# A change to a kernel

A Trainium2 kernel in raw Bass. Each change is traced through the code before it is run; then its result is given, and at the end why.

## The inputs

From the reference program:

~~~python
kernel_name = 'mk_xattn_ffn_d4_seqx_r8_65de11'
~~~

The reference program's inputs, by name, type and shape:

~~~text
x: float32 [2, 256, 512]
ctx_4096: float32 [2, 512, 512]
mask_1x1xSxS2_ff0: float32 [1, 1, 256, 512]
L0_xattn_x1_scale: float32 [1]
L0_xattn_x1_zp: float32 [1]
L0_xattn_x2_scale: float32 [1]
L0_xattn_x2_zp: float32 [1]
L0_ffn_qweight: int32 [8, 512, 16]
L0_ffn_lut4: float32 [512, 16]
L0_ffn_lut8: float32 [512, 256]
L0_ffn_bias: float32 [512]
L1_xattn_Wq_d: float32 [512, 64]
L1_xattn_W_qk: float32 [64, 512]
L1_xattn_Wkv_d: float32 [512, 32]
L1_xattn_Wv_u: float32 [32, 512]
L1_ffn_w_gate: float32 [1376, 512]
L1_ffn_w_up: float32 [1376, 512]
L1_ffn_w_down: float32 [512, 1376]
L1_ffn_s_gate: float32 [1]
L1_ffn_s_up: float32 [1]
L1_ffn_s_down: float32 [1]
L2_xattn_q_proj_w: float32 [4096, 512]
L2_xattn_k_proj_w: float32 [1024, 512]
L2_xattn_v_proj_w: float32 [1024, 512]
L2_xattn_o_proj_w: float32 [512, 4096]
L2_xattn_q_norm_w: float32 [128]
L2_xattn_k_norm_w: float32 [128]
L2_ffn_router_weight: float32 [64, 512]
L2_ffn_router_bias: float32 [64]
L2_ffn_expert_bias: float32 [64, 512]
L3_xattn_conv_w: float32 [1, 2, 7]
L3_xattn_bn_gamma: float32 [1]
L3_xattn_bn_beta: float32 [1]
L3_ffn_Wb: float32 [512, 512]
L3_ffn_bias: float32 [512]
L3_ffn_Wr: float32 [8, 512]
L3_ffn_A: float32 [8, 16, 512]
L3_ffn_Bm: float32 [8, 512, 16]
~~~

## The kernel

This version passes the check below. Parts that the changes do not touch are left out, as marked.

~~~python
from contextlib import ExitStack
import numpy as np
import concourse.bass as bass
from concourse import mybir
F32, BF16, I32, U16, F32R = mybir.dt.float32, mybir.dt.bfloat16, mybir.dt.int32, mybir.dt.uint16, mybir.dt.float32r
ALU = mybir.AluOpType
ACT = mybir.ActivationFunctionType
AX = mybir.AxisListType
P = 128
B, SEQ, D = 2, 256, 512
CTX = 512
TILES = B * SEQ // P
TPB = SEQ // P
KT = D // P
CTILES = B * CTX // P
# ... lines 16 to 19 left out
class Own:
    def __init__(self, engine, semaphore):
        self.engine, self.semaphore, self.count = engine, semaphore, 0
    def __call__(self, instruction):
        instruction.then_inc(self.semaphore, 1)
        self.count += 1
    def wait(self):
        self.engine.wait_ge(self.semaphore, self.count)
class Core:
    def __init__(self, nc, stack):
        self.nc, self.stack, self.norms, self.turned, self.label = nc, stack, 0, 0, ""
        self.used, self.stale = [], []
        sb = self.sbuf
        self.x = sb("x", [P, TILES, D], F32)
        self.xn = sb("xn", [P, TILES, D], F32)
        self.xnT = sb("xnT", [P, KT, TILES * P], F32)
        self.ctxT = sb("ctxT", [P, KT, B * CTX], F32)
        self.ident = sb("ident", [P, P], F32)
        self.ident16 = sb("ident16", [P, P], BF16)
        self.ones = sb("ones", [P, P], F32)
        self.minus_half = sb("minus_half", [P, 8], F32)
        self.stats = sb("stats", [P, TILES, 6], F32)
        self.meanvar = sb("meanvar", [P, TILES, 2], F32)
        self.varep = sb("varep", [P, TILES], F32)
        self.rstd = sb("rstd", [P, TILES], F32)
        bisection_buffers(self)
        self.bank = [stack.enter_context(nc.psum_tensor(f"bank{i}", [P, 512], F32)) for i in range(BANKS)]
        self.vown = Own(nc.vector, self.keep("vector_own"))
        self.pown = Own(nc.gpsimd, self.keep("gpsimd_own"))
        self.aown = Own(nc.scalar, self.keep("scalar_own"))
        self.variance_ready = self.keep("variance_ready")
        self.rstd_ready = self.keep("rstd_ready")
        self.xn_ready = self.keep("xn_ready")
        self.xnT_in_psum = self.keep("xnT_in_psum")
        self.down_psum = self.keep("down_psum")
        self.last_updated = self.keep("last_updated")
        self.down_scale = self.sbuf("down_scale", [P, TILES], F32)
        self.xnT_ready = self.keep("xnT_ready")
        self.x_loaded = self.keep("x_loaded")
        self.tile_variance = self.keep("tile_variance")
        self.tile_rstd = self.keep("tile_rstd")
        self.tile_xn = self.keep("tile_xn")
        self.tile_norms = 0
        self.ctxT_loaded = self.keep("ctxT_loaded")
    def sbuf(self, name, shape, dtype, stack=None, side="left"):
        return (stack or self.stack).enter_context(self.nc.sbuf_tensor(self.label + name, shape, dtype, side=side))
# ... lines 66 to 68 left out
    def begin(self, layer):
        self.label = layer.__name__ + "_"
# ... lines 71 to 74 left out
    def keep(self, name):
        return self.stack.enter_context(self.nc.semaphore(name))
def at(step, per, c):
    i, offset = step
    return per * offset + c if i is None else i * (2 * per) + (per * offset + c)
def after(step, steps=1):
    return step[0], step[1] + steps
def is_start(step):
    return step[0] is None and step[1] == 0
class LoopOwn:
    def __init__(self, engine, semaphore, i, per, base):
        self.engine, self.semaphore, self.i, self.per, self.base, self.count = engine, semaphore, i, per, base, 0
    def __call__(self, instruction):
        instruction.then_inc(self.semaphore, 1)
        self.count += 1
# ... lines 90 to 95 stand in the diff
    def __call__(self, instruction):
        instruction.then_inc(self.semaphore, 1)
        self.count += 1
    def wait(self):
        self.engine.wait_ge(self.semaphore, at(self.step, self.per, self.count))
# ... lines 101 to 103 left out
def norm_statistics(k):
    v = k.nc.vector
    for t in range(TILES):
        k.vown(v.bn_stats(k.stats[:, t, :], k.x[:, t, :]))
    k.vown.wait()
    for t in range(TILES):
        k.vown(v.bn_aggr(k.meanvar[:, t, :], k.stats[:, t, :]))
    k.vown.wait()
    v.tensor_scalar(k.varep[:, :], k.meanvar[:, :, 1], EPS, None, ALU.add).then_inc(k.variance_ready, 1)
def norm_rows(k, n, halves=None):
    v = k.nc.vector
    v.wait_ge(k.rstd_ready, n + 1)
    for t in range(TILES):
        to, source = k.xn[:, t, :], k.x[:, t, :]
        if halves is not None:
# ... lines 119 to 140 left out
def tile_norms_vector(k, n, ready=None):
    v, own = k.nc.vector, k.vown
    done = {}
    def stats(t):
        if ready is not None:
# ... lines 146 to 148 left out
    def aggregate(t):
        v.wait_ge(own.semaphore, done["s", t])
        own(v.bn_aggr(k.meanvar[:, t, :], k.stats[:, t, :]))
        done["a", t] = own.count
    def variance(t):
        v.wait_ge(own.semaphore, done["a", t])
        v.tensor_scalar(k.varep[:, t:t + 1], k.meanvar[:, t, 1:2], EPS, None, ALU.add).then_inc(k.tile_variance, 1)
    def rows(t):
# ... lines 157 to 176 left out
    v, own = k.nc.vector, k.vown
# ... lines 178 to 199 left out
class TernaryWeights:
    PIECES = [(GATE, f, P, INNER) for f in range(KT)] + [(UP, f, P, INNER) for f in range(KT)] + \
# ... lines 202 to 204 left out
    def __init__(self, k, stack, dram, scratch):
        sb = lambda name, shape, dtype: k.sbuf("tw_" + name, shape, dtype, stack)
        small = lambda name, shape, dtype: k.sbuf("tw_" + name, shape, dtype)
        self.dram, self.scratch = dram, scratch
        self.total = small("total", [P, len(self.PIECES)], F32)
        self.sums = small("sums", [P, 3], F32)
        self.bound = small("bound", [P, 2, 3], F32)
        self.winv = small("winv", [P, 3], F32)
        self.wscale = small("wscale", [P, 3], F32)
        self.scales = small("scales", [P, 3], F32)
        self.raw = sb("raw", [P, 2, PIECE], F32)
        self.rounded = sb("rounded", [P, 2, PIECE], BF16)
        names = ("scales_loaded", "zeroed", "summed", "total_psum", "totals_taken", "bounds_ready", "rounded_ready")
        self.scales_loaded, self.zeroed, self.summed, self.total_psum, self.totals_taken, self.bounds_ready, \
            self.rounded_ready = (k.keep("tw_" + x) for x in names)
        self.loaded = [k.keep(f"tw_loaded{p}") for p in range(2)]
        self.stored = [k.keep(f"tw_stored{p}") for p in range(2)]
# ... lines 222 to 225 left out
def ternary_load(k, i, loads_before):
    tw, sp = k.ternary, k.nc.sync
    w, f, rows, width = tw.PIECES[i]
# ... lines 229 to 245 left out
def ternary_sums_scalar(k, i):
    tw, a = k.ternary, k.nc.scalar
    _, _, rows, width = tw.PIECES[i]
# ... lines 249 to 252 left out
    a.activation(raw, raw, ACT.Abs, accum_out=tw.total[0:rows, i:i + 1]).then_inc(tw.summed, 1)
def ternary_sums_vector(k, i):
    tw, v = k.ternary, k.nc.vector
    _, _, rows, width = tw.PIECES[i]
# ... lines 257 to 264 left out
def ternary_bounds_vector(k, bank):
# ... lines 266 to 269 left out
        last = k.vown(v.tensor_reduce(tw.sums[:, w:w + 1], bank[:, tw.FIRST_OF[w]:tw.FIRST_OF[w + 1]], AX.X, ALU.add))
    k.vown.wait()
    v.engine_nop().then_inc(tw.totals_taken, 1)
    k.vown(v.tensor_scalar(tw.sums[:, :], tw.sums[:, :], 1.0 / (INNER * D), None, ALU.mult))
    k.vown.wait()
    k.vown(v.tensor_scalar(tw.bound[:, 0, :], tw.sums[:, :], EPS, None, ALU.add))
    k.vown(v.tensor_tensor(tw.wscale[:, :], tw.sums[:, :], tw.scales[:, :], ALU.mult))
    k.vown.wait()
    k.vown(v.reciprocal(tw.winv[:, :], tw.bound[:, 0, :]))
    k.vown(v.tensor_scalar(tw.bound[:, 1, :], tw.bound[:, 0, :], -1.0, None, ALU.mult))
    k.vown.wait()
# ... lines 281 to 284 left out
    for i, (w, f, rows, width) in enumerate(tw.PIECES):
# ... lines 286 to 296 left out
def ternary_round_sync(k):
    tw, sp = k.ternary, k.nc.sync
    count = len(tw.PIECES)
    def store(i):
        w, f, rows, width = tw.PIECES[i]
# ... lines 302 to 306 left out
        sp.dma_start(ternary_of(tw.scratch[w], w, f, rows, width, 3 * P), source).then_inc(tw.stored[n % 2], 16)
    sp.wait_ge(tw.summed, count)
# ... lines 309 to 317 left out
def layer0(k, dram):
# ... lines 319 to 323 left out
    PLANES, BITS = 4, 32
# ... lines 325 to 328 left out
    CODES = 2 ** PLANES
    OT = D // P
    with ExitStack() as s:
# ... lines 332 to 360 left out
        S_ = {x: k.sem(f"l0_{x}") for x in names}
# ... lines 362 to 364 left out
        with nc.Block(no_gpsimd_drain=True) as block:
            @block.sync
            def _(sp):
# ... lines 368 to 375 left out
                sp.dma_start(k.ctxT[:, :, :], dram["ctxT"].rearrange("(f p) r -> p f r", p=P)).then_inc(k.ctxT_loaded, 16)
# ... lines 377 to 379 left out
            def _(g):
# ... lines 381 to 414 left out
            def _(v):
# ... lines 416 to 419 left out
                def choose(o):
                    v.wait_ge(S_["leaves_ready"], o + 1)
                    if o in BY_POOL:
                        v.wait_ge(S_["leaves_pool"], list(BY_POOL).index(o) + 1)
                    left = tree[:, o % BUFFERS, :, :]
                    for level in range(1, PLANES):
                        step = 2 ** (level - 1)
                        count = CODES // 2 // (2 * step)
# ... lines 428 to 495 left out
            def _(a):
# ... lines 497 to 569 left out
            def _(pe):
# ... lines 571 to 668 left out
class ContextParts:
    def __init__(self, k, stack):
        self.parts = k.sbuf("context_parts", [P, 2, KT, B * CTX], F32R, stack, side="right")
        self.high, self.low = k.keep("context_high"), k.keep("context_low")
def context_split(k):
    c, g = k.context, k.nc.gpsimd
    for f in range(KT):
        g.tensor_copy(c.parts[:, 0, f, :], k.ctxT[:, f, :]).then_inc(c.high, 1)
        g.wait_ge(c.high, f + 1)
        g.tensor_tensor(c.parts[:, 1, f, :], k.ctxT[:, f, :], c.parts[:, 0, f, :], ALU.subtract).then_inc(c.low, 1)
class LatentWeights:
    def __init__(self, k, stack):
        sb = lambda name, shape, dtype: k.sbuf("l1_" + name, shape, dtype, stack)
        self.wq = sb("wq", [P, KT, 2 * LQ], F32)
        self.wkv = sb("wkv", [P, KT, P], F32)
        self.raw_v = sb("raw_v", [P, D], F32)
        self.raw_qk = sb("raw_qk", [P, HEADS1 * P], F32)
        self.wqk = sb("wqk", [P, 2, HEADS1 * P], F32R)
        self.wv = sb("wv", [P, D], F32R)
        self.keysT = sb("keysT", [P, B, CTX], F32R)
        self.qk_loaded, self.ctx_loaded, self.wq_loaded, self.wqk_high, self.wqk_low, self.wv_high, self.keys_psum, \
            self.keys_high = (k.keep("l1w_" + x) for x in ("qk_loaded", "ctx_loaded", "wq_loaded", "wqk_high", "wqk_low",
                                                           "wv_high", "keys_psum", "keys_high"))
# ... lines 692 to 703 left out
def layer1_attention(k, dram):
# ... lines 705 to 708 left out
    HEADS, HD = HEADS1, D // HEADS1
    SCALE = LKV ** -0.5
    QUADS = HEADS // 4
    UNITS = TILES * HEADS
# ... lines 713 to 718 left out
    with ExitStack() as s:
# ... lines 720 to 730 left out
        k.flags = k.xn[:, 3, :].bitcast(BF16).rearrange("p (j c) -> p j c", j=2)
# ... lines 732 to 735 left out
        S_ = {x: k.sem(f"l1a_{x}") for x in names}
        S, T, O, Q, X = k.bank[0:3], k.bank[3:5], k.bank[5], k.bank[6], k.bank[7]
        first = k.bank[0:2]
# ... lines 739 to 747 left out
        with nc.Block(no_gpsimd_drain=True) as block:
            @block.sync
            def _(sp):
# ... lines 751 to 753 left out
            def _(g):
# ... lines 755 to 760 left out
            def _(pe):
# ... lines 762 to 830 left out
                for b in range(B):
                    pe.wait_ge(k.xnT_ready, TILES * m + TPB * (b + 1))
                    rows = slice(b * SEQ, (b + 1) * SEQ)
# ... lines 834 to 865 left out
            def _(v):
# ... lines 867 to 920 left out
                counts = 0
# ... lines 922 to 965 left out
            def _(a):
# ... lines 967 to 971 left out
                def exponentials(u):
# ... lines 973 to 975 left out
                    a.activation(probs[:, u % 4, :], S[u % 3][:, :], ACT.Exp, bias=negmax[:, tile(u), head(u):head(u) + 1],
                                 accum_out=sums[:, tile(u), head(u):head(u) + 1]).then_inc(S_["probs_ready"], 1)
# ... lines 978 to 1012 left out
def layer1_ffn(k, dram):
# ... lines 1014 to 1020 left out
    with ExitStack() as s:
# ... lines 1022 to 1046 left out
        half = lambda h: slice(h * TPB, (h + 1) * TPB)
        G, U, T, O = k.bank[0:2], k.bank[2:4], k.bank[4:6], k.bank[6:8]
        with nc.Block(no_gpsimd_drain=True) as block:
            @block.sync
            def _(sp):
# ... lines 1052 to 1061 left out
            def _(g):
# ... lines 1063 to 1068 left out
            def _(a):
# ... lines 1070 to 1073 left out
                for t in range(TILES):
                    a.wait_ge(k.tile_xn, TILES * n + t + 1)
                    a.activation(t1[:, t, :], k.xn[:, t, :], ACT.Abs, accum_out=beta[:, t:t + 1]).then_inc(beta_ready, 1)
                x4T_copy(0)
                x4T_copy(1)
                def x8T_copy(t):
                    for half, (first, last) in enumerate(((0, 8), (8, IT))):
                        a.wait_ge(x8T_psum, 2 * t + half + 1)
                        rows = P if half == 0 else TAIL
# ... lines 1083 to 1108 left out
            def _(v):
# ... lines 1110 to 1190 left out
            def _(pe):
# ... lines 1192 to 1201 left out
                def turn8(t):
                    pe.wait_ge(x8_ready, t + 1)
                    for f in range(IT):
                        rows = P if f < IT - 1 else TAIL
                        half = f // 8
                        if f % 8 == 0 and t >= 1:
                            pe.wait_ge(x8T_ready, 2 * (t - 1) + half + 1)
# ... lines 1209 to 1226 left out
                def down(t):
# ... lines 1228 to 1231 left out
                    for f in range(IT):
                        rows = P if f < IT - 1 else TAIL
# ... lines 1234 to 1261 left out
class GroupWeights:
    def __init__(self, k, stack, dram):
        sb = lambda name, shape, dtype: k.sbuf("l2_" + name, shape, dtype, stack)
        self.sp = k.nc.sync
        self.ctxT2 = k.context.parts
        self.wq = sb("wq2", [P, 2, KT, GW2], F32R)
        self.wkv = sb("wkv2", [P, 2, KT, 2 * HD2], F32R)
        self.raw_kv = sb("raw_kv", [P, KT, 2 * HD2], F32)
        self.raw_q = sb("raw_qo", [P, KT, GW2], F32)
        self.wq_dram = dram["wqT"].rearrange("(f p) (g c) -> g p f c", p=P, c=GW2)
        self.wkv_dram = dram["wkvT"].rearrange("(f p) (g c) -> g p f c", p=P, c=2 * HD2)
        self.kv_loaded, self.q_loaded, self.kv_high, self.q_high, self.kv_low, self.q_low = (k.keep("l2w_" + x) for x in (
            "kv_loaded", "q_loaded", "kv_high", "q_high", "kv_low", "q_low"))
# ... lines 1275 to 1284 left out
        last = g.tensor_tensor(gw.wkv[:, 1, f:f + 2], gw.raw_kv[:, f:f + 2, :], gw.wkv[:, 0, f:f + 2], ALU.subtract)
# ... lines 1286 to 1290 left out
        last = g.tensor_tensor(gw.wq[:, 1, f], gw.raw_q[:, f, :], gw.wq[:, 0, f], ALU.subtract)
# ... lines 1292 to 1300 left out
def layer2_attention(k, dram):
    nc, n, gw = k.nc, k.tile_norms - 1, k.group_weights
    HEADS, GROUPS, HD, REP, GW = 32, GROUPS2, HD2, REP2, GW2
    STEPS = GROUPS * B
    UNITS = REP * TPB
    PAIRS = REP
    CHUNKS = 1 + TPB
    KV = CPB // 2
    COPIES = KV + TPB
# ... lines 1310 to 1320 stand in the diff
        wo = k.sbuf("wo2", [P, 2, REP, D], F32R, s)
        raw_o = gw.raw_q
        rows = k.xn
        k.flags = k.xn[:, 3, :].bitcast(BF16).rearrange("p (j c) -> p j c", j=2)
        masked = k.xnT[:, 0:2, :]
# ... lines 1326 to 1332 left out
        values = k.sbuf("values2", [P, 2, CTILES, HD], F32R, s)
# ... lines 1334 to 1337 left out
        probsT = k.sbuf("probsT2", [P, 2, 2, CPB, SEQ], F32R, s)
        statistics = k.stats[:, :, :].rearrange("p t s -> p (t s)")
        negmax, sums, inverse = (statistics[:, j * UNITS:(j + 1) * UNITS] for j in range(3))
        names = ("mask_loaded", "o_loaded", "o_high", "o_low", "xnT_psum", "xnT_high", "xnT_low",
                 "keyscale_ready", "stepped", "kv_psum", "q_psum", "rows_copied",
# ... lines 1343 to 1349 stand in the diff
        batch = lambda step: step[1] % B
        def group(step):
            i, offset = step
            return offset // 2 if i is None else i + offset // 2
        def kv_bank(step, j):
            return (S if is_start(step) else J)[j]
        def chunk_rows(step, c):
            return probs[:, 2, :] if is_start(step) and c == KEYS else rows[:, c, :]
        def added(step, c):
            return at(after(step), TPB, c)
        def headed(step, c):
            return at(after(step), 2, c)
        def turned(step, c):
            b, source = batch(step), R[:, :]
            if c == KEYS:
# ... lines 1365 to 1370 stand in the diff
                def load_o(group):
                    sp.dma_start(raw_o[:, :, :], wo_dram[group]).then_inc(S_["o_loaded"], 16)
                def spread_inverse(step):
                    sp.wait_ge(S_["inverse_ready"], at(step, 1, 1))
                    sp.dma_start(k.inverse_dram[:, :], inverse).then_inc(S_["inverse_stored"], 16)
                    sp.wait_ge(S_["inverse_stored"], at(step, 16, 16))
                    sp.dma_start(spread, k.inverse_dram.rearrange("q u -> (q u)").unsqueeze(0)
                                 .broadcast_to([P, P * UNITS])).then_inc(S_["spread_loaded"], 16)
                def run(step, last=False):
                    if step[1] % 2 == 1:
                        if not last:
                            sp.wait_ge(gw.kv_low, group(step) + 2)
                            gw.load_kv(group(step) + 2)
                        sp.wait_ge(gw.q_low, group(step) + 2)
                        load_o(group(step))
                        if not last:
                            sp.wait_ge(S_["o_low"], 2 * group(step) + 2)
                            gw.load_q(group(step) + 2)
                    spread_inverse(step)
# ... lines 1390 to 1397 left out
                run((None, 0))
                with sp.Fori(0, STEPS // 2 - 1) as i:
                    run((i, 1))
                    run((i, 2))
                run((None, STEPS - 1), last=True)
# ... lines 1403 to 1406 left out
            def _(g):
# ... lines 1408 to 1414 left out
                def o_weights_low(step, half):
                    heads = slice(half * REP // 2, (half + 1) * REP // 2)
                    if half == 0:
# ... lines 1418 to 1420 left out
                def norm(step, own, c):
                    g.wait_ge(S_["rows_copied"], at(step, COPIES, KV if c == KEYS else KV + c + 1))
                    g.sem_inc(S_["stepped"], 1)
# ... lines 1424 to 1430 left out
                def scale_heads(step, j):
                    heads = slice(2 * j, 2 * j + 2)
# ... lines 1433 to 1436 left out
                    factors = spread.rearrange("p (q u) -> p u q", u=UNITS)[:, 2 * TPB * j:2 * TPB * (j + 1), :]
                    g.tensor_tensor(now, now, factors, ALU.mult).then_inc(S_["mix_scaled"], 1)
                    g.wait_ge(S_["out_added"], added(after(step, -1), TPB))
                    g.wait_ge(S_["mix_scaled"], at(step, 2, j + 1))
                    g.sem_inc(S_["stepped"], 1)
                    g.tensor_copy(headsT[:, 0, heads, :], mixed[:, heads, :]).then_inc(S_["heads_high"], 1)
# ... lines 1443 to 1459 stand in the diff
                        return
# ... lines 1461 to 1467 stand in the diff
                g.sem_inc(S_["heads_low"], 2)
                own = StepOwn(g, S_["gpsimd_steps"], start, 2 * CHUNKS)
                tile_norm_gpsimd(k, n, 2)
# ... lines 1471 to 1481 stand in the diff
            @block.tensor
            def _(pe):
                def product(out, stationary, moving, half=None):
                    count = len(stationary)
                    tiles = range(count) if half is None else range(count)[half * count // 2:(half + 1) * count // 2]
                    for f in tiles:
                        for x, (a, b) in enumerate(PARTS):
                            last = pe.matmul(out, stationary[f][a], moving[f][b], start=f == 0 and x == 0,
                                             stop=f == count - 1 and x == 2)
                    return last
                def project_kv(step, j, h):
                    if j == 0 and h == 0:
                        pe.wait_ge(gw.kv_low, group(step) + 1)
                    if h == 0 and step[0] is None and step[1] == 1:
                        pe.wait_ge(S_["rows_copied"], KV + j + 1)
                    elif h == 0:
                        pe.wait_ge(S_["rows_copied"], at(after(step, -1), COPIES, KV + j + 1))
                        pe.wait_ge(S_["out_added"], added(after(step, -3), j + 1))
# ... lines 1500 to 1505 left out
                def project_q(step, t, half):
                    if half == 0 and t == 0:
                        pe.wait_ge(gw.q_low, group(step) + 1)
                    if half == 0 and not is_start(step):
                        pe.wait_ge(S_["values_low"], at(step, KV, t + 1))
                    token = (batch(step) * TPB + t) * P
                    if half == 0 and is_start(step):
                        pe.wait_ge(k.last_updated, t + 1)
                        pe.wait_ge(S_["xnT_low"], t + 1)
                    last = product(J[t][:, :],
                                   [[xnT2[:, a, f, token:token + P] for a in range(2)] for f in range(KT)],
                                   [[wq[:, b, f, :] for b in range(2)] for f in range(KT)], half)
                    if half == 1:
                        last.then_inc(S_["q_psum"], 1)
                def project_out(step, t, half, drained=None):
                    if t == 0:
                        pe.wait_ge(S_["o_low"], 2 * group(step) + half + 1)
                        pe.wait_ge(S_["heads_low"], headed(step, half + 1))
                    if half == 0 and drained is not None:
                        pe.wait_ge(S_["rows_copied"], at(drained, COPIES, KV + t + 1))
                    elif half == 0:
                        pe.wait_ge(S_["out_added"], added(after(step, -1), t + 1))
                    token = t * P
                    last = product(J[t][:, :],
                                   [[headsT[:, a, h, token:token + P] for a in range(2)] for h in range(REP)],
                                   [[wo[:, x, h, :] for x in range(2)] for h in range(REP)], half)
                    if half == 1:
                        last.then_inc(S_["out_psum"], 1)
# ... lines 1534 to 1541 left out
                def scores(step, u):
                    h, q = u // TPB, u % TPB
                    if not is_start(step) or u >= 2:
                        pe.wait_ge(S_["max_ready"], at(step, UNITS, u - 1))
# ... lines 1546 to 1553 left out
                def turn_probs(step, u):
                    if not is_start(step) or u >= 2:
                        pe.wait_ge(S_["probsT_low"], at(step, UNITS, u - 1))
                    pe.wait_ge(S_["exp_ready"], at(step, UNITS, u + 1))
# ... lines 1558 to 1561 left out
                def mix(step, p):
                    if not is_start(step) or p >= 1:
                        pe.wait_ge(S_["mix_copied"], at(step, PAIRS, p))
                    pe.wait_ge(S_["probsT_low"], at(step, UNITS, 2 * p + 2))
# ... lines 1566 to 1569 left out
                def fill(step, u, first, last):
                    following, before = after(step), after(step, -1)
# ... lines 1572 to 1586 left out
                    if not first:
                        drained = None if last else following
                        if u == 5:
                            project_out(before, 0, 0, drained)
                        if u == 6:
                            project_out(before, 0, 1, drained)
                        if u == 7:
                            project_out(before, 1, 0, drained)
                            project_out(before, 1, 1, drained)
                def run(step, first=False, last=False):
                    following, before = after(step), after(step, -1)
                    for u in range(UNITS):
                        fill(step, u, first, last)
                        turn_probs(step, u)
                        if u + 2 < UNITS:
                            scores(step, u + 2)
                        elif not last:
                            scores(following, u + 2 - UNITS)
                        if u == 0 and not first:
                            mix(before, PAIRS - 1)
                        if u == 2:
                            mix(step, 0)
                        if u == 5:
                            mix(step, 1)
                        if u == 6:
                            mix(step, 2)
                        if not last and u in (4, 5, 6):
                            turn_rows(following, TURNS[u - 4])
                start, final = (None, 0), (None, STEPS - 1)
# ... lines 1616 to 1622 left out
                pe.sem_inc(S_["kv_psum"], 1)
# ... lines 1624 to 1649 left out
            def _(a):
                def sum_squares(c, h, source):
                    return a.activation(squares[:, h, :], source, ACT.Square,
                                        accum_out=ssq[:, c, h:h + 1])
# ... lines 1654 to 1675 left out
                def rowsT_high(step, c):
                    a.wait_ge(S_["rowsT_psum"], at(step, CHUNKS, TURNS.index(c) + 1))
# ... lines 1678 to 1682 left out
                def exponentials(step, u):
                    a.wait_ge(S_["max_ready"], at(step, UNITS, u + 1))
                    if u >= 3:
                        a.wait_ge(S_["probsT_psum"], at(step, UNITS, u - 2))
                    elif not is_start(step):
                        a.wait_ge(S_["probsT_psum"], at(step, UNITS, min(u - 1, 0)))
                    a.activation(probs[:, u % 3, :], masked[:, u % 2, :], ACT.Exp, bias=negmax[:, u:u + 1],
                                 scale=-1.0, accum_out=sums[:, u:u + 1]).then_inc(S_["exp_ready"], 1)
                def probsT_high(step, u):
                    p = u // 2
                    a.wait_ge(S_["probsT_psum"], at(step, UNITS, u + 1))
# ... lines 1694 to 1697 left out
                def copy_mixed(step, p):
                    a.wait_ge(S_["mix_psum"], at(step, PAIRS, p + 1))
                    a.wait_ge(S_["heads_low"], headed(after(step, -1), p // 2 + 1))
# ... lines 1701 to 1714 left out
                def run(step, first=False, last=False):
                    following, before = after(step), after(step, -1)
                    odd = step[1] % 2 == 1
                    for u in range(UNITS):
                        if u == 1 and not first:
                            copy_mixed(before, PAIRS - 1)
                        if not last:
                            if u in (2, 3):
                                copy_kv(following, u - 2)
                            if u == 4:
                                copy_q(following, 0)
                            if u in (5, 6, 7):
                                rowsT_high(following, TURNS[u - 5])
                            if u == 5:
                                copy_q(following, 1)
                        if u in (3, 6, 7):
                            copy_mixed(step, (3, 6, 7).index(u))
                        if u + 1 < UNITS:
                            exponentials(step, u + 1)
                        elif not last:
                            exponentials(following, 0)
                        probsT_high(step, u)
                        if odd and u == 1:
                            o_weights_high(step)
                        if not odd and u == 4:
                            kv_weights_high(group(step) + 1)
                        if not odd and u in (5, 6):
                            q_weights_high(group(step) + 1, u - 5)
                start, final = (None, 0), (None, STEPS - 1)
# ... lines 1744 to 1760 left out
                run(start, first=True)
                with a.Fori(0, STEPS // 2 - 1) as i:
                    run((i, 1))
                    run((i, 2))
                run(final, last=True)
                copy_mixed(final, PAIRS - 1)
            @block.vector
            def _(v):
# ... lines 1769 to 1773 left out
                def rowsT_low(step, c):
                    v.wait_ge(S_["rowsT_high"], at(step, CHUNKS, TURNS.index(c) + 1))
# ... lines 1776 to 1781 left out
                def maximum(step, u):
                    v.wait_ge(S_["scores_psum"], at(step, UNITS, u + 1))
                    if not is_start(step) or u >= 2:
                        v.wait_ge(S_["exp_ready"], at(step, UNITS, u - 1))
                    v.sem_inc(S_["stepped"], 1)
                    v.tensor_tensor_reduce(masked[:, u % 2, :], S[u % 2][:, :], mask[:, u % TPB, :], -1.0, 3.4e38,
                                           ALU.add, ALU.min, negmax[:, u:u + 1]).then_inc(S_["max_ready"], 1)
                def invert(step):
                    v.wait_ge(S_["exp_ready"], at(step, UNITS, UNITS))
                    v.wait_ge(S_["heads_low"], headed(after(step, -1), 2))
                    v.reciprocal(inverse, sums).then_inc(S_["inverse_ready"], 1)
                def probsT_low(step, u):
                    p = u // 2
                    v.wait_ge(S_["probsT_high"], at(step, UNITS, u + 1))
                    columns = slice(u % 2 * P, (u % 2 + 1) * P)
                    v.tensor_tensor(probsT[:, 1, p % 2, :, columns], T[u % 2][:, :].rearrange("p (c q) -> p c q", c=CPB),
                                    probsT[:, 0, p % 2, :, columns], ALU.subtract).then_inc(S_["probsT_low"], 1)
                def add_out(step, t):
                    v.wait_ge(S_["out_psum"], at(step, TPB, t + 1))
                    tile = batch(step) * TPB + t
# ... lines 1802 to 1816 stand in the diff
                            rowsT_low(following, TURNS[u - 5])
                        if u + 1 < UNITS:
                            maximum(step, u + 1)
                        elif not last:
                            maximum(following, 0)
                        if not last:
                            if u in (2, 3):
                                values_low(following, u - 2)
                            if u == 5:
# ... lines 1826 to 1842 stand in the diff
                    v.tensor_tensor(xnT2[:, 1, :, t * P:(t + 1) * P], T[t % 2][:, :].rearrange("p (f c) -> p f c", f=KT),
                                    xnT2[:, 0, :, t * P:(t + 1) * P], ALU.subtract).then_inc(S_["xnT_low"], 1)
                def last_update(t):
                    v.wait_ge(k.down_psum, t + 1)
                    v.scalar_tensor_tensor(k.x[:, t, :], J[t - TPB][:, :], k.down_scale[:, t:t + 1], k.x[:, t, :],
# ... lines 1848 to 1851 left out
                turned_low(0)
                last_update(3)
                turned_low(1)
                tile_rows_vector(k, n, 2)
                tile_variance_vector(k, 3)
# ... lines 1857 to 1891 stand in the diff
    k.found = k.sbuf("found", [P, CTILES], I32)
# ... lines 1893 to 1898 stand in the diff
def row_tile(ctxT, r):
    return ctxT[:, r // B, r % B * CTX:(r % B + 1) * CTX]
def bisection_start_count(k, own, j):
    own.wait()
    for r in (2 * j, 2 * j + 1):
        own(k.nc.vector.tensor_scalar(k.flags[:, r % 2], row_tile(k.ctxT, r), 0.0, 0.0, ALU.is_ge, ALU.add,
                                      accum_out=k.counts[:, r:r + 1]))
def bisection_start_update(k, own):
    v = k.nc.vector
    bit, mask = k.bits[:, 0, :], k.bits[:, 1, :]
    own(v.memset(k.set_bit[:, :], -1))
    own(v.memset(bit, 2 ** 30))
    own.wait()
    own(v.tensor_scalar(k.flip[:, :], k.counts[:, :], float(TOPK), None, ALU.is_lt))
    own(v.tensor_scalar(k.candidate[:, :], k.set_bit[:, :], 1, None, ALU.logical_shift_right))
    own.wait()
    own(v.tensor_scalar(mask, k.flip[:, :], -1.0, None, ALU.mult))
    own.wait()
    own(v.tensor_scalar(k.found[:, :], mask, 31, None, ALU.logical_shift_left))
    own(v.tensor_tensor(mask, mask, k.candidate[:, :], ALU.bitwise_xor))
# ... lines 1919 to 1921 left out
    own(v.tensor_tensor(k.candidate[:, :], k.found[:, :], mask, ALU.bitwise_or))
FRONT_COUNTS = 2
def first_flags(k):
    return k.xnT[:, 0, :].bitcast(BF16).rearrange("p (j c) -> p j c", j=2)
def bisection_count(k, own, j, flags=None):
    own.wait()
# ... lines 1928 to 1941 stand in the diff
    own.wait()
    if piece == 0:
        for j in two:
            own(v.tensor_scalar(k.flags[:, j], row[j], limit[:, r + j:r + j + 1], 0.0, ALU.is_gt, ALU.add,
                                accum_out=k.above[:, r + j:r + j + 1]))
    if piece == 1:
        for j in two:
            own(v.tensor_scalar(row[j][:, SEQ:2 * SEQ], row[j][:, 0:SEQ], limit[:, r + j:r + j + 1], None, ALU.is_equal))
        own(v.tensor_scalar(k.left[:, r:r + 2], k.above[:, r:r + 2], -1.0, float(TOPK), ALU.mult, ALU.add))
    if piece == 2:
        for j in two:
            own(v.tensor_tensor_scan(row[j][:, 0:SEQ], row[j][:, SEQ:2 * SEQ], row[j][:, SEQ:2 * SEQ], 0.0, ALU.add, ALU.max))
    if piece == 3:
        for j in two:
            own(v.scalar_tensor_tensor(row[j][:, SEQ:2 * SEQ], row[j][:, 0:SEQ], k.left[:, r + j:r + j + 1],
                                       row[j][:, SEQ:2 * SEQ], ALU.is_le, ALU.mult))
    if piece == 4:
        for j in two:
# ... lines 1960 to 1965 stand in the diff
    own.wait()
    own(v.scalar_tensor_tensor(k.enough[:, :], k.counts[:, :], float(TOPK), k.flip[:, :], ALU.is_ge, ALU.not_equal))
    own.wait()
    own(v.tensor_tensor(k.set_bit[:, :], k.enough[:, :], bit, ALU.mult))
    own.wait()
    own(v.tensor_tensor(k.found[:, :], k.found[:, :], k.set_bit[:, :], ALU.bitwise_or))
    own(v.tensor_scalar(k.bits[:, :, :], k.bits[:, :, :], 1, None, ALU.logical_shift_right))
    own.wait()
    own(v.tensor_tensor(k.candidate[:, :], k.found[:, :], lower, ALU.bitwise_or))
TAPS = 7
HALF = TAPS // 2
def tail(k, dram):
# ... lines 1978 to 1985 left out
    with ExitStack() as s:
# ... lines 1987 to 2031 left out
        S_ = {x: k.sem(f"tail_{x}") for x in names}
# ... lines 2033 to 2036 left out
        with nc.Block(no_gpsimd_drain=True) as block:
            @block.sync
            def _(sp):
# ... lines 2040 to 2057 left out
            def _(g):
# ... lines 2059 to 2069 left out
            def _(pe):
# ... lines 2071 to 2111 left out
                for j, (blk, c) in enumerate((blk, c) for blk in (1, 0, 2) for c in range(2)):
                    first, end = max(0, 1 - blk), min(KT, KT + 1 - blk)
# ... lines 2114 to 2157 left out
                for t in range(TILES):
                    pe.matmul(last_bank(t)[:, :], lowT[:, t * P:(t + 1) * P], bm[:, :],
                              start=False, stop=True, skip_group_check=True).then_inc(S_["out_psum"], 1)
            @block.vector
            def _(v):
# ... lines 2163 to 2311 left out
                for t in range(TILES):
                    v.wait_ge(S_["out_psum"], t + 1)
                    v.tensor_tensor(k.x[:, t, :], last_bank(t)[:, :], k.x[:, t, :], ALU.add).then_inc(S_["x_done"], 1)
            @block.scalar
            def _(a):
# ... lines 2317 to 2336 left out
                for b in range(B):
                    for branch in range(BRANCHES):
                        a.wait_ge(S_["parts_ready"], 2 * b + branch + 1)
                        for f in range(KT):
                            last = a.activation(gated[:, branch, f, b, :], parts[:, branch, f, b, :], ACT.Copy,
                                                accum_out=features[:, 1, f, branch, b:b + 1])
# ... lines 2343 to 2359 left out
def build(nc, dram, out):
# ... lines 2361 to 2363 left out
    with ExitStack() as stack:
        k = Core(nc, stack)
        k.inverse_dram = inverse
        def run(*layers):
            for layer in layers:
                k.begin(layer)
                layer(k, dram)
# ... lines 2371 to 2412 left out
        for row in range(P):
# ... lines 2414 to 2422 left out
def kernel(**inputs):
# ... lines 2424 to 2429 left out
    for name, a in layout({n: _np.asarray(v) for n, v in inputs.items()}).items():
        arrays[f"in_{name}"] = a
        dram[name] = nc.dram_tensor(f"in_{name}", a.shape, _mybir.dt.from_np(a.dtype), kind="ExternalInput").ap()
# ... lines 2433 to 2435 left out
~~~

## The check

Each version is built for the chip and then run in the instruction-level simulator with its race detector on. The run must end, and the outputs must be finite and agree with the reference within bounds. A version can fail by a data race, a semaphore race, a deadlock, NaN or inf, wrong values, a read of memory that it has not written, or a refusal by the build. The simulator fills memory that was never written with NaN and refuses most reads of bytes that still belong to an earlier tile.

## Change 1, to the kernel above

~~~diff
--- before.py
+++ after.py
@@ -90,6 +90,15 @@
     def wait(self):
         value = self.base + self.count
         self.engine.wait_ge(self.semaphore, value if self.i is None else self.i * self.per + value)
+class Steps:
+    def __init__(self, engine, semaphore, step, per, first):
+        self.engine, self.semaphore, self.step, self.per, self.count = engine, semaphore, step, per, first
+    def __call__(self, instruction):
+        instruction.then_inc(self.semaphore, 1)
+        self.count += 1
+    def wait(self, but=0):
+        if self.step[0] is not None or self.count > but:
+            self.engine.wait_ge(self.semaphore, at(self.step, self.per, self.count - but))
 class StepOwn:
     def __init__(self, engine, semaphore, step, per):
         self.engine, self.semaphore, self.step, self.per, self.count = engine, semaphore, step, per, 0
@@ -1310,11 +1319,13 @@
     SCALE = HD ** -0.5
     KEYS = TPB
     TURNS = (KEYS, 0, 1)
-    CHOICE = {STEPS - 2: (0,), STEPS - 1: (2, 4, 6)}
-    OWN_START, OWN_STEP = BISECT_PER_ROUND - 2 * FRONT_COUNTS, 2 * BISECT_PER_ROUND
-    OWN_AT = {x: OWN_START + OWN_STEP * x for x in (0, 1, 2, STEPS - 3, STEPS - 2)}
-    OWN_AT[STEPS - 1] = OWN_AT[STEPS - 2] + BISECT_PER_ROUND + CHOICE_COUNT
-    OWN_END = OWN_AT[STEPS - 1] + 3 * CHOICE_COUNT
+    COUNTS_AT = (0, 3, 5, 8, 10, 13, 15, 18, 20)
+    HALF_ROUNDS = COUNTS_AT[-1] // HALF_ROWS
+    SEARCHED = 2 * (BITS - 2)
+    WHOLE, REST = divmod(SEARCHED, HALF_ROUNDS)
+    LOOPS = (WHOLE - 1) // 2
+    CHOICE = {STEPS - 4 + j: 2 * j for j in range(4)}
+    CHOICE_AT = (0, 1, 2, 3, 5)
     with ExitStack() as s:
         ctxT2, wq, wkv = gw.ctxT2, gw.wq, gw.wkv
         xnT2 = k.sbuf("xnT2", [P, 2, KT, TILES * P], F32R, s)
@@ -1343,7 +1354,7 @@
                  "gpsimd_steps", "rows_normed", "rowsT_psum", "rowsT_high", "rowsT_low", "values_high",
                  "values_low", "scores_psum", "max_ready", "exp_ready", "inverse_ready", "inverse_stored", "spread_loaded",
                  "probsT_psum", "probsT_high", "probsT_low", "mix_psum", "mix_copied", "mix_scaled", "heads_high",
-                 "heads_low", "out_psum", "out_added", "bisection")
+                 "heads_low", "out_psum", "out_added", "rows_counted", "search_updated", "choice")
         S_ = {x: k.sem(f"l2a_{x}") for x in names}
         S, T, V, R, J = k.bank[0:2], k.bank[2:4], k.bank[4], k.bank[5], k.bank[6:8]
         wo_dram = dram["woT"].rearrange("(g h p) c -> g p h c", p=P, h=REP)
@@ -1365,6 +1376,13 @@
                 return [keysT[:, part, b * CTX:(b + 1) * CTX] for part in range(2)], source
             return ([queriesT[:, part, :, c * P:(c + 1) * P] for part in range(2)],
                     source.rearrange("p (h q) -> p h q", h=REP))
+        def half_rounds(step):
+            i, offset = step
+            return HALF_ROUNDS if i is not None or offset < WHOLE else REST if offset == WHOLE else 0
+        def search_steps(j):
+            return BEGIN_STEPS + UPDATES * (2 + j)
+        def half_of(step, j):
+            return (HALF_ROUNDS * step[1] + j) % 2
         with nc.Block(no_gpsimd_drain=True) as block:
             @block.sync
             def _(sp):
@@ -1443,17 +1461,26 @@
                     g.wait_ge(S_["heads_high"], at(step, 2, j + 1))
                     g.tensor_tensor(headsT[:, 1, heads, :], mixed[:, heads, :], headsT[:, 0, heads, :], ALU.subtract)\
                      .then_inc(S_["heads_low"], 1)
+                def updates(step, j):
+                    return Steps(g, S_["search_updated"], step, UPDATES * HALF_ROUNDS, search_steps(j))
+                def update_half(step, j):
+                    if j < half_rounds(step):
+                        g.wait_ge(S_["rows_counted"], at(step, COUNTS_AT[-1], HALF_ROWS * (2 + j)))
+                        search_update(k, updates(step, j), half_of(step, j), step[1] == WHOLE and j >= REST - 2)
                 def run(step, first=False, last=False):
                     following, before = after(step), after(step, -1)
                     odd = step[1] % 2 == 1
                     own = StepOwn(g, S_["gpsimd_steps"], following, 2 * CHUNKS)
                     if not first:
+                        update_half(before, 4)
                         scale_heads(before, 0)
                         scale_heads(before, 1)
+                    update_half(step, 0)
                     if odd:
                         o_weights_low(step, 0)
                     if not last:
                         norm(following, own, KEYS)
+                    update_half(step, 1)
                     if odd:
                         o_weights_low(step, 1)
                     if last:
@@ -1461,7 +1488,9 @@
                     norm(following, own, 0)
                     if not odd:
                         kv_weights_low(step)
+                    update_half(step, 2)
                     norm(following, own, 1)
+                    update_half(step, 3)
                     if not odd:
                         q_weights_low(step)
                 start = (None, 0)
@@ -1471,11 +1500,17 @@
                 norm(start, own, KEYS)
                 tile_norm_gpsimd(k, n, 3)
                 norm(start, own, 0)
+                search_begin(k, Steps(g, S_["search_updated"], start, UPDATES * HALF_ROUNDS, 0))
+                search_update(k, updates(start, -2), 0, False)
                 norm(start, own, 1)
+                g.wait_ge(S_["rows_counted"], HALF_ROWS)
+                search_update(k, updates(start, -1), 1, False)
                 run(start, first=True)
-                with g.Fori(0, STEPS // 2 - 1) as i:
+                with g.Fori(0, LOOPS) as i:
                     run((i, 1))
                     run((i, 2))
+                for x in range(2 * LOOPS + 1, STEPS - 1):
+                    run((None, x))
                 run((None, STEPS - 1), last=True)
                 for j in range(2):
                     scale_heads((None, STEPS - 1), j)
@@ -1802,15 +1837,11 @@
                     v.tensor_tensor(k.x[:, tile, :], J[t][:, :], k.x[:, tile, :], ALU.add).then_inc(S_["out_added"], 1)
                 def run(step, first=False, last=False):
                     following, before = after(step), after(step, -1)
-                    own = LoopOwn(v, S_["bisection"], step[0], 2 * OWN_STEP, OWN_AT[step[1]])
-                    pairs = CHOICE.get(step[1], ())
-                    pieces = [(r, piece) for r in pairs for piece in range(CHOICE_PIECES)]
-                    chosen_from = 4 if step[1] == STEPS - 2 else 0 if pairs else UNITS
+                    rows = HALF_ROWS * half_rounds(step)
+                    own = Steps(v, S_["rows_counted"], step, COUNTS_AT[-1], HALF_ROWS)
                     for u in range(UNITS):
                         if u:
                             probsT_low(step, u - 1)
-                        elif not first:
-                            probsT_low(before, UNITS - 1)
                         if u == UNITS - 1:
                             invert(step)
                         if not last and u in (6, 7):
@@ -1826,17 +1857,16 @@
                                 rowsT_low(following, KEYS)
                         if not first and u == 7:
                             add_out(before, 0)
-                        if u < chosen_from:
-                            bisection_count(k, own, u % 4)
-                            if u % 4 == 3:
-                                bisection_update(k, own)
-                        else:
-                            units = UNITS - chosen_from
-                            at_u = [(x - chosen_from) * len(pieces) // units for x in (u, u + 1)]
-                            for r, piece in pieces[at_u[0]:at_u[1]]:
-                                choose_piece(k, own, r, piece)
+                        for x in range(*(min(c, rows) for c in COUNTS_AT[u:u + 2])):
+                            j, row = divmod(x, HALF_ROWS)
+                            if row == 0:
+                                v.wait_ge(S_["search_updated"], at(step, UPDATES * HALF_ROUNDS, search_steps(j - 1)))
+                            row_count(k, own, HALF_ROWS * half_of(step, j) + row)
+                        if step[1] in CHOICE and u in CHOICE_AT:
+                            choose_piece(k, choosing, CHOICE[step[1]], CHOICE_AT.index(u))
                     if not first:
                         add_out(before, 1)
+                    probsT_low(step, UNITS - 1)
                 start, final = (None, 0), (None, STEPS - 1)
                 def turned_low(t):
                     v.wait_ge(S_["xnT_high"], t + 1)
@@ -1857,35 +1887,37 @@
                 v.wait_ge(S_["mask_loaded"], 48)
                 v.scalar_tensor_tensor(keyscale[:, 0:1], weights[:, 0:1], SCALE, weights[:, 1:2], ALU.mult, ALU.mult)\
                  .then_inc(S_["keyscale_ready"], 1)
-                own = LoopOwn(v, S_["bisection"], None, 2 * OWN_STEP, 0)
+                own, choosing = Steps(v, S_["rows_counted"], start, COUNTS_AT[-1], 0), Own(v, S_["choice"])
                 values_low(start, 0)
                 values_low(start, 1)
                 tile_rows_vector(k, n, 3)
                 rowsT_low(start, KEYS)
-                for j in range(FRONT_COUNTS, 4):
-                    bisection_count(k, own, j, first_flags(k))
+                for r in range(HALF_ROWS, CTILES):
+                    row_count(k, own, r, first_flags(k))
                 rowsT_low(start, 0)
                 turned_low(2)
                 turned_low(3)
                 own.wait()
                 maximum(start, 0)
                 rowsT_low(start, 1)
-                bisection_update(k, own)
                 v.sem_inc(S_["out_added"], TPB)
                 run(start, first=True)
-                with v.Fori(0, STEPS // 2 - 2) as i:
+                with v.Fori(0, LOOPS) as i:
                     run((i, 1))
                     run((i, 2))
-                run((None, STEPS - 3))
-                run((None, STEPS - 2))
+                for x in range(2 * LOOPS + 1, STEPS - 1):
+                    if x in CHOICE:
+                        v.wait_ge(S_["search_updated"], search_steps(SEARCHED) - 4)
+                    run((None, x))
                 run(final, last=True)
-                probsT_low(final, UNITS - 1)
                 for t in range(TPB):
                     add_out(final, t)
                 v.wait_ge(S_["out_added"], TPB * (STEPS + 1))
-                v.wait_ge(S_["bisection"], OWN_END)
+                choosing.wait()
 TOPK = 154
-BISECT_PER_ROUND = 8 + 5
+BITS = 31
+HALF_ROWS = 4
+UPDATES, BEGIN_STEPS = 5, 2
 def bisection_buffers(k):
     k.flip = k.sbuf("flip", [P, CTILES], F32)
     k.counts = k.sbuf("counts", [P, CTILES], F32)
@@ -1893,6 +1925,9 @@
     k.candidate = k.sbuf("candidate", [P, CTILES], I32)
     k.bits = k.sbuf("bits", [P, 2, CTILES], I32)
     k.enough = k.sbuf("enough", [P, CTILES], F32)
+    k.sign = k.sbuf("sign", [P, CTILES], I32)
+    k.half_bit = k.sbuf("half_bit", [P, CTILES], I32)
+    k.move = k.sbuf("move", [P, CTILES], I32)
     k.set_bit = k.sbuf("set_bit", [P, CTILES], I32)
     k.above = k.sbuf("above", [P, CTILES], F32)
     k.left = k.sbuf("left", [P, CTILES], F32)
@@ -1928,14 +1963,10 @@
     for r in (2 * j, 2 * j + 1):
         own(k.nc.vector.tensor_scalar((k.flags if flags is None else flags)[:, r % 2], row_tile(k.ctxT, r), k.candidate[:, r:r + 1].bitcast(F32), 0.0,
                                       ALU.is_gt, ALU.add, accum_out=k.counts[:, r:r + 1]))
-def bisection_rounds(k, rounds):
-    for _ in range(rounds):
-        for j in range(4):
-            bisection_count(k, k.vown, j)
-        bisection_update(k, k.vown)
-    k.vown.wait()
-CHOICE_PIECES = 5
-CHOICE_COUNT = 2 + 3 + 2 + 2 + 2
+def row_count(k, own, r, flags=None):
+    own.wait(but=1)
+    own(k.nc.vector.tensor_scalar((k.flags if flags is None else flags)[:, r % 2], row_tile(k.ctxT, r), k.candidate[:, r:r + 1].bitcast(F32), 0.0,
+                                  ALU.is_gt, ALU.add, accum_out=k.counts[:, r:r + 1]))
 def choose_piece(k, own, r, piece):
     v, two, limit = k.nc.vector, (0, 1), k.found[:, :].bitcast(F32)
     row = [row_tile(k.ctxT, r + j) for j in two]
@@ -1960,6 +1991,26 @@
             own(v.tensor_tensor(row[j][:, 0:SEQ], k.flags[:, j, 0:SEQ], row[j][:, SEQ:2 * SEQ], ALU.add))
 def chosen(k, b):
     return k.ctxT[:, :, b * CTX:b * CTX + SEQ]
+def search_begin(k, own):
+    g, tested = k.nc.gpsimd, 2.0 ** (BITS - 2)
+    own(g.tensor_scalar(k.sign[:, :], k.flip[:, :], -2.0, 1.0, ALU.mult, ALU.add))
+    own(g.tensor_scalar(k.half_bit[:, :], k.flip[:, :], -tested, 0.5 * tested, ALU.mult, ALU.add))
+def search_update(k, own, half, last):
+    g, rows = k.nc.gpsimd, slice(HALF_ROWS * half, HALF_ROWS * (half + 1))
+    bit, move, candidate = (k.sign if last else k.half_bit)[:, rows], k.move[:, rows], k.candidate[:, rows]
+    own.wait()
+    if last:
+        own(g.tensor_scalar(move, k.counts[:, rows], float(TOPK), None, ALU.is_ge))
+    else:
+        own(g.tensor_scalar(k.above[:, rows], k.counts[:, rows], float(TOPK), -0.5, ALU.is_ge, ALU.add))
+        own.wait()
+        own(g.tensor_scalar(move, k.above[:, rows], 2.0, None, ALU.mult))
+    own.wait()
+    own(g.tensor_tensor(move, move, bit, ALU.mult))
+    own.wait()
+    if not last:
+        own(g.tensor_scalar(bit, bit, 0.5, None, ALU.mult))
+    own(g.tensor_tensor(k.found[:, rows] if last else candidate, candidate, move, ALU.add))
 def bisection_update(k, own):
     v = k.nc.vector
     bit, lower = k.bits[:, 0, :], k.bits[:, 1, :]
~~~

### Trace

1. The hunks, in order.
   - A `Steps` class: a counter on one semaphore that starts from a given `first`, with `wait(but=0)`.
   - Constants: `CHOICE` is redefined and `OWN_*` go. `COUNTS_AT`, `HALF_ROUNDS`, `SEARCHED`, `WHOLE`, `REST`, `LOOPS` and `CHOICE_AT` arrive.
   - Semaphore `bisection` becomes `rows_counted`, `search_updated` and `choice`.
   - Helpers `half_rounds`, `search_steps`, `half_of`.
   - GpSimd: `updates`, `update_half`, calls in `run`, a start sequence, and a loop of `LOOPS` trips followed by unrolled steps.
   - Vector: `run` counts rows through `COUNTS_AT`; `probsT_low(step, 7)` moves to the end of the run; `choose_piece` goes under `choosing`; the loop is shortened and the tail wait changed.
   - New buffers `sign`, `half_bit`, `move`; `row_count` replaces `bisection_rounds`; `search_begin` and `search_update` are new on GpSimd.

2. Numbers. The printed uses (u up to 7, `copy_mixed` pairs 0, 1, 2 and `PAIRS - 1`) give UNITS 8, REP 4 and, with 32 heads, GROUPS 8, so STEPS = 16. COUNTS_AT[-1] = 20 and HALF_ROWS = 4, so HALF_ROUNDS = 5. SEARCHED = 2·29 = 58. `divmod(58, 5)` gives WHOLE = 11, REST = 3. LOOPS = 5. Loop steps are 1..10, then 11..14 unrolled, then 15. CHOICE = {12: 0, 13: 2, 14: 4, 15: 6}. Half rounds: 11 steps of 5 plus 3 makes 58.

3. Does shortening two engines' loops disagree with the others, which keep `Fori(0, 7)`? `at((i, o), per, c)` is per·(2i+o)+c and `at((None, x), ...)` is per·x+c, so both name the same step number; `group` gives i + o//2 and x//2, equal too. Parity of `half_of` is that of 5·step, kept by the even 2i. This closes.

4. Is the arithmetic right? One round was done before this layer, since the old code ran 1 + 28 + 1 = 30 rounds here for 31 bits. The new code has one round at the start and 29 more. At bit b the candidate moves by ±2^(b-1): `half_bit` starts at ±2^28 for bit 29. `move` is ±1 times a power of two, exact in fp32. The add has candidate, move and output all I32; the Trainium skill's GPSIMD page states that such a `tensor_tensor` add is exact and wrapping. The last update gives candidate + {0, 1}·sign. With flip 0 the candidate is found, so found or found + 1. With flip 1, the exact lower mask lies partly in left-out lines 1919 to 1921; candidate - 1 or candidate is right if that mask equals the bit, which the xor of 0x7FFFFFFF and -1 suggests. Nothing wrong shows in the printed lines.

5. Are the operands legal? All new GpSimd operands are SBUF tensors, none in PSUM. `sign` and `half_bit` are written by `search_begin` before the first `search_update`, whose `own.wait()` asks for 2, the two `search_begin` increments. First read after write is ordered.

6. Is the count side ordered? The start counts rows 4..7, so `rows_counted` = 4, and `g.wait_ge(S_["rows_counted"], HALF_ROWS)` precedes update -1. Step 0, j = 0: the vector engine counts rows 0..3 from 4 to 8, and GpSimd waits for 4·2 = 8. Before it counts, the vector engine waits for `search_steps(-1)` = 7, which is begin plus update -2. A middle step, s = 6, j = 2: vector wait 150 + `search_steps(1)` = 150 + 17 = 167; after update 5·6 + 0 = 30 the total is 2 + 5·33 = 167. They agree. `row_count` waits for all but one, and flags alternate by r % 2, so the slot two counts back is done.

7. Does the moved `probsT_low` or the new GpSimd waiting make a cycle? The vector's j = 2 rows at u = 3 need `update_half(step, 0)`, behind `scale_heads(before, ·)`. That needs the last mix of `before`, whose `probsT_low(before, 7)` now ends the earlier run, and whose tensor and scalar parts stand at u = 0 and 1. No cycle appears there. j = 3 sits at u = 4, behind `norm(following, own, KEYS)`, fed by `copy_kv` at scalar u = 2 and 3. That also closes on the printed lines.

8. Do `Steps` counts match increments in the last updates? A normal `search_update` makes these increments: above, move, product, bit, add = 5 = UPDATES. With `last` it makes move, product, add = 3: `if not last:` skips the bit and the `else` arm is skipped. `last` is `step[1] == WHOLE and j >= REST - 2`, so at step 11 it holds for j = 1 and for j = 2.

9. Step 11 by hand, on GpSimd.
   - j = 0: `first` = `search_steps(0)` = 12; `own.wait()` asks for 25·11 + 12 = 287. Increments so far are 2 + 5·57 = 287 (updates -2 to 54). It makes five: 292.
   - j = 1, last: `search_steps(1)` = 17, wait for 275 + 17 = 292, met. Three increments: 295.
   - j = 2, last: `search_steps(2)` = 22, so `own.wait()` asks for 275 + 22 = 297.

10. Can 297 be reached? `Steps.wait` skips only if the step is static and count is at most `but`; here count is 22 and `but` 0, so it waits. `search_updated` is incremented only by `Steps` objects on GpSimd: `search_begin` and `search_update`. The only later increments come from this same update, queued behind the wait. The value stays at 295. `half_rounds((None, 11))` is 3, so j = 2 is not skipped, and its counts exist: the vector waited for 275 + 17 = 292, met, and counts to 220 + 4·4 = 236, which GpSimd's first wait takes. So the engine passes that wait and stops on 297.

11. Does the vector side confirm the shortfall? Before step 12 it waits for `search_steps(SEARCHED) - 4` = 302 - 4 = 298, that is 295 + 3: the final total allows for two missing increments per last update, while the base of the second last update does not allow for the two missing from the first. The vector engine then waits for 298 for ever, and through it the tensor, scalar and sync engines stall.

12. Remaining places: `choosing` uses a plain running count on `choice` and is awaited at the end, so it holds. `above` is shared between GpSimd and `choose_piece`, with the 298 wait between them.

13. Weighing: the riskiest access is the shared candidate and counts traffic, which the semaphore values order up to step 11. The certain fault, on every schedule, is the wait for 297 with the semaphore stuck at 295. The forecast is a hang.

Verdict before the run: it deadlocks (chance of passing: 4 in 100).

### Result

The version deadlocked.

~~~text
DeadlockException: Deadlock detected!
simulate(): machine quiescent with 18 timeline(s) still parked — deadlock:
  Core 0: PL waits for an instruction of its own.
  The program has branches, so an instruction said to be still to come may never run.
  Core 0: PL is stuck at I-3835 (TensorScalarPtr, kernel.py:2003): l2a_search_updated (Se
~~~

## Trying a fix

Steps 9 and 10 found it: PL is stuck on `l2a_search_updated`, fitting the wait for 297 at 295; the cut message prints no value. The base of update j = 2 must drop the two increments that j = 1 skips. Correcting it in `updates` preserves the vector's 298.

~~~diff
--- before.py
+++ after.py
@@ -1463,5 +1463,6 @@
                      .then_inc(S_["heads_low"], 1)
                 def updates(step, j):
-                    return Steps(g, S_["search_updated"], step, UPDATES * HALF_ROUNDS, search_steps(j))
+                    skipped = 2 if step[1] == WHOLE and j == REST - 1 else 0
+                    return Steps(g, S_["search_updated"], step, UPDATES * HALF_ROUNDS, search_steps(j) - skipped)
                 def update_half(step, j):
                     if j < half_rounds(step):
~~~

At step 11, j = 2 now starts from 275 + 20 = 295. Its inner waits ask for 296 and 297, its last increment gives 298, and the vector engine passes before step 12. No other update meets the condition. The remaining risk lies in steps 12 to 15, which the hang may have hidden: the choice pieces, the flags and the left-out mask lines. Their printed counts and order hold, so a pass is likely. Chance of passing: 86 in 100.

The patched version passed the check.

The pass confirms the missing two increments: the wait for j = 2 is met and the search and choice run to the end with agreeing values; the patched version was not run on a chip. The patch cures the fault and gives up no overlap and no part of the change. "must drop" is too strong: two padding increments per last update, with the vector's wait raised from 298 to 302, would also do.

## Why change 1 failed

The rule is the code's own: a wait on a semaphore that only the waiting engine increments must not exceed the increments issued ahead of it. Before the change, the vector engine made every count and update of the search in this layer on its own `bisection` semaphore, and the absolute bases in `OWN_AT` were laid out for those fixed totals. A chip would hang too: the Trainium skill's page on debugging hangs lists unsatisfiable semaphore waits as a cause (not run).

The trace in hindsight. The forecast was right. Steps 8 to 10 decided it; their counts recount correctly, and both runs bear them out.

Step 11's "The vector engine then waits for 298 for ever" is likely false. The stuck `update_half(step, 2)` stands ahead of `norm(following, own, 1)`, and the vector engine's step 11 has `rowsT_low(following, TURNS[u - 5])` at u = 7 for chunk 1, so it likely parks there before reaching 298. The tensor wait linking these is left out. Its clause that the tensor and scalar engines stall through the vector engine likely falls with it: the turn of chunk 1, at tensor u = 6 and scalar u = 7, likely waits on that same `norm`. Its sum 295 + 3 = 298 is right.

Step 4 partly rested on a guess about left-out lines for the mask; step 2 inferred UNITS, REP and STEPS from uses. The deadlock left the search's values and the races after step 11 open; the patched version's pass settles both as far as the check reaches. It showed no second fault.

To carry over. Where a routine's final call makes fewer semaphore increments than the rest, recount the absolute base of every later call, and check whether the short form runs more than once in a row.
